# A change to a kernel

A Trainium2 kernel in Tile for eight cores. Each change is traced through the code before it is run; then its result is given, and at the end why.

## The inputs

From the reference program:

~~~python
kernel_name = 'mk_adaln_d1_jaxref_r8_7c7725'
~~~

The reference program's inputs, by name, type and shape, before any split over the cores:

~~~text
L0_attn_x: bfloat16 [8, 256, 256]
L0_attn_W_qkv: bfloat16 [8192, 256]
L0_attn_W_z: bfloat16 [4096, 256]
L0_attn_W_b: bfloat16 [32, 256]
L0_attn_W_a: bfloat16 [32, 256]
L0_attn_conv_w: bfloat16 [8192, 1, 4]
L0_attn_dt_bias: bfloat16 [32]
L0_attn_A_log: bfloat16 [32]
L0_attn_norm_w: bfloat16 [128]
L0_attn_W_out: bfloat16 [256, 4096]
L0_ffn_gate_w: bfloat16 [16, 256]
L0_ffn_W1: bfloat16 [16, 176, 256]
L0_ffn_W2: bfloat16 [16, 256, 176]
L0_ffn_W3: bfloat16 [16, 176, 256]
L0_ffn_Ws1: bfloat16 [352, 256]
L0_ffn_Ws2: bfloat16 [256, 352]
L0_ffn_Ws3: bfloat16 [352, 256]
L0_c: bfloat16 [8, 256]
L0_wmod: bfloat16 [256, 1536]
~~~

## The kernel

This version passes the check below.

~~~python
import concourse.bass as bass
import concourse.tile as tile
from concourse import mybir
from concourse.kernels.custom_comms.mesh import tile_mesh_allgather_device, tile_mesh_alltoall_device
BF = mybir.dt.bfloat16
F32 = mybir.dt.float32
ALU = mybir.AluOpType
ACT = mybir.ActivationFunctionType
ALL = ("core_a", "core_b", "hbm")
GROUPS = [list(range(8))]
P = 128
NB = 8
BLK = 396
VTB = 10
def input_shard_spec():
    return {
        "L0_attn_x": (ALL, None, None),
        "L0_attn_W_z": (ALL, None),
        "L0_attn_W_b": (ALL, None),
        "L0_attn_W_a": (ALL, None),
        "L0_attn_dt_bias": (ALL,),
        "L0_attn_A_log": (ALL,),
        "L0_attn_W_out": (None, ALL),
        "L0_ffn_W1": (ALL, None, None),
        "L0_ffn_W2": (ALL, None, None),
        "L0_ffn_W3": (ALL, None, None),
        "L0_ffn_Ws1": (ALL, None),
        "L0_ffn_Ws2": (None, ALL),
        "L0_ffn_Ws3": (ALL, None),
        "L0_c": (ALL, None),
    }
def kernel(tc, ins, outs):
    nc = tc.nc
    out = outs[0]
    V, S, G, PE, SY = nc.vector, nc.scalar, nc.gpsimd, nc.tensor, nc.sync
    pid = SY.partition_id()
    import contextlib
    with contextlib.ExitStack() as st:
        cp = st.enter_context(tc.tile_pool(name="const", bufs=1))
        wp = st.enter_context(tc.tile_pool(name="wts", bufs=1))
        big = st.enter_context(tc.tile_pool(name="big", bufs=1))
        wk = st.enter_context(tc.tile_pool(name="work", bufs=2))
        sm = st.enter_context(tc.tile_pool(name="small", bufs=4))
        ps = st.enter_context(tc.psum_pool(name="ps", bufs=1))
        dr = st.enter_context(tc.tile_pool(name="dr", bufs=1, space=bass.MemoryType.DRAM))
        prep_cm = tc.tile_pool(name="prep", bufs=1)
        pp_ = prep_cm.__enter__()
        def pst(shape, dt, tag, bufs):
            return ps.tile(shape, dt, tag=tag, bufs=bufs, name="ps_" + tag)
        def psA(dt=F32, n=512):
            return pst([P, n], dt, "A", 3)
        def psB(dt=F32, n=512):
            return pst([P, n], dt, "B", 4)
        def psC(dt=F32, n=512):
            return pst([P, n], dt, "C", 1)
        def bc(ap, n):
            return ap.unsqueeze(len(ap.shape)).to_broadcast([*ap.shape, n])
        def tt(eng, o, a, b, op):
            return eng.tensor_tensor(out=o, in0=a, in1=b, op=op)
        cT = cp.tile([P, 2], BF, name="cT")
        S.dma_start(out=cT[:], in_=ins["L0_c"][0].rearrange("(k p) -> p k", p=P))
        wmod = pp_.tile([P, 2, 1536], BF, name="wmod")
        wmv = ins["L0_wmod"].rearrange("(k p) n -> p k n", p=P)
        S.dma_start(out=wmod[:, :, 0:512], in_=wmv[:, :, 0:512])
        x_sb = cp.tile([P, 2, 256], BF, name="x_sb")
        SY.dma_start(out=x_sb[:], in_=ins["L0_attn_x"][0].rearrange("(k p) d -> p k d", p=P))
        zw = sm.tile([P, 1], F32, name="zw", bufs=1)
        V.memset(zw[:], 0.0)
        S.activation(out=zw[:], in_=zw[:], func=ACT.Tanh)
        wqn = pp_.tile([P, 8, 256], BF, name="wqn")
        cwn = cp.tile([P, 8, 4], BF, name="cwn")
        Wq = ins["L0_attn_W_qkv"]
        Cw = ins["L0_attn_conv_w"]
        for base, n, m in ((2048, 256, 2), (0, 256, 0), (4096, 512, 4)):
            k = n // P
            SY.dma_start(out=wqn[:, m : m + k, :], in_=Wq[bass.ds(pid * n + base, n), :].rearrange("(m p) h -> p m h", p=P))
            SY.dma_start(out=cwn[:, m : m + k, :], in_=Cw[bass.ds(pid * n + base, n), :, :].rearrange("(m p) o j -> p m (o j)", p=P))
        nab = pp_.tile([24, 256], BF, name="nab")
        SY.dma_start(out=nab[0:4, :], in_=ins["L0_attn_W_b"][:, :])
        SY.dma_start(out=nab[4:8, :], in_=ins["L0_attn_W_a"][:, :])
        SY.dma_start(out=nab[8:24, :], in_=ins["L0_ffn_gate_w"][:, :])
        bias8 = cp.tile([P, 8], BF, name="bias8")
        V.memset(bias8[:], 0.0)
        SY.dma_start(out=bias8[:, 4:8], in_=ins["L0_attn_dt_bias"][:].unsqueeze(0).to_broadcast([P, 4]))
        alog = cp.tile([P, 4], BF, name="alog")
        SY.dma_start(out=alog[:], in_=ins["L0_attn_A_log"][:].unsqueeze(0).to_broadcast([P, 4]))
        nw = cp.tile([P, 1], BF, name="nw")
        SY.dma_start(out=nw[:], in_=ins["L0_attn_norm_w"][:].unsqueeze(1))
        wzn = pp_.tile([P, 4, 256], BF, name="wzn")
        SY.dma_start(out=wzn[:], in_=ins["L0_attn_W_z"].rearrange("(m p) h -> p m h", p=P))
        won = pp_.tile([P, 2, 512], BF, name="won")
        SY.dma_start(out=won[:], in_=ins["L0_attn_W_out"].rearrange("(m p) h -> p m h", p=P))
        SY.dma_start(out=wmod[:, :, 512:1536], in_=wmv[:, :, 512:1536])
        w13n = []
        for wname, sname in (("L0_ffn_W1", "L0_ffn_Ws1"), ("L0_ffn_W3", "L0_ffn_Ws3")):
            t = pp_.tile([P, 4, 256], BF, name="n" + wname)
            w = ins[wname].rearrange("e i d -> (e i) d")
            s = ins[sname]
            SY.dma_start(out=t[:, 0:2, :], in_=w[0:256, :].rearrange("(m p) d -> p m d", p=P))
            SY.dma_start(out=t[0:96, 2, :], in_=w[256:352, :])
            SY.dma_start(out=t[96:128, 2, :], in_=s[0:32, :])
            SY.dma_start(out=t[0:12, 3, :], in_=s[32:44, :])
            w13n.append(t)
        w2n = pp_.tile([P, 2, BLK], BF, name="w2n")
        for e in range(2):
            SY.dma_start(out=w2n[:, :, 176 * e : 176 * e + 176], in_=ins["L0_ffn_W2"][e].rearrange("(k p) i -> p k i", p=P))
        SY.dma_start(out=w2n[:, :, 352:396], in_=ins["L0_ffn_Ws2"].rearrange("(k p) i -> p k i", p=P))
        idf = cp.tile([P, P], F32, name="idf")
        G.memset(idf[:], 1.0)
        G.affine_select(out=idf[:], in_=idf[:], pattern=[[-1, P]], compare_op=ALU.is_equal, fill=0.0, base=0, channel_multiplier=1)
        ident = cp.tile([P, P], BF, name="ident")
        V.tensor_copy(out=ident[:], in_=idf[:])
        triu = cp.tile([P, P], F32, name="triu")
        G.memset(triu[:], 1.0)
        G.affine_select(out=triu[:], in_=triu[:], pattern=[[1, P]], compare_op=ALU.is_ge, fill=0.0, base=0, channel_multiplier=-1)
        mneg = cp.tile([P, P], BF, name="mneg")
        V.tensor_scalar(out=mneg[:], in0=triu[:], scalar1=-1.0, scalar2=1e30, op0=ALU.add, op1=ALU.mult)
        selid = cp.tile([P, 32], BF, name="selid")
        tt(V, selid[:], ident[:, 0:32], ident[:, 32:64], ALU.add)
        tt(V, selid[:], selid[:], ident[:, 64:96], ALU.add)
        ones1 = cp.tile([P, 1], BF, name="ones1")
        V.memset(ones1[:], 1.0)
        cneg = cp.tile([P, 32], F32, name="cneg")
        V.memset(cneg[:], -0.5)
        cpos = cp.tile([P, 32], F32, name="cpos")
        V.memset(cpos[:], 0.5)
        th_c = sm.tile([P, 2], F32, name="th_c")
        S.activation(out=th_c[:], in_=cT[:], func=ACT.Tanh, scale=0.5)
        sc_c = sm.tile([P, 2], F32, name="sc_c")
        V.scalar_tensor_tensor(out=sc_c[:], in0=th_c[:], scalar=1.0, in1=cT[:], op0=ALU.add, op1=ALU.mult)
        csil = cp.tile([P, 2, 2, P], BF, name="csil")
        V.tensor_scalar(out=csil[:, 0], in0=bc(sc_c[:], P), scalar1=0.5, scalar2=None, op0=ALU.mult)
        V.scalar_tensor_tensor(out=csil[:, 1], in0=bc(sc_c[:], P), scalar=0.5, in1=csil[:, 0], op0=ALU.mult, op1=ALU.subtract)
        modB = cp.tile([P, 4, 256], F32, name="modB")
        def modmm(i):
            pm = psA()
            for k in range(4):
                PE.matmul(pm[:], lhsT=csil[:, k // 2, k % 2, :], rhs=wmod[:, k % 2, 512 * i : 512 * i + 512], start=k == 0, stop=k == 3)
            return pm
        def modpart(i):
            pm = modmm(i)
            S.copy(out=modB[:, 2 * i - 2 : 2 * i, :].rearrange("p a b -> p (a b)"), in_=pm[:])
        def plus1(i):
            V.tensor_scalar_add(out=modB[:, i, :], in0=modB[:, i, :], scalar1=1.0)
        def gatesign(i):
            sg = sm.tile([P, 256], F32, name="f256", bufs=4)
            V.tensor_scalar(out=sg[:], in0=modB[:, i, :], scalar1=0.0, scalar2=2.0, op0=ALU.is_ge, op1=ALU.mult)
            ab = sm.tile([P, 256], F32, name="f256", bufs=4)
            V.scalar_tensor_tensor(out=ab[:], in0=modB[:, i, :], scalar=-1.0, in1=modB[:, i, :], op0=ALU.mult, op1=ALU.max)
            V.tensor_scalar(out=modB[:, i, :], in0=ab[:], scalar1=0.25, scalar2=None, op0=ALU.max)
            V.scalar_tensor_tensor(out=modB[:, i, :], in0=sg[:], scalar=-1.0, in1=modB[:, i, :], op0=ALU.add, op1=ALU.mult)
        def ln_stats(src):
            st6 = sm.tile([P, 6], F32, name="st6")
            V.bn_stats(out=st6[:], in_=src)
            mv = sm.tile([P, 2], F32, name="mv")
            V.bn_aggr(out=mv[:], in_=st6[:])
            ve = sm.tile([P, 1], F32, name="ve")
            V.tensor_scalar_add(out=ve[:], in0=mv[:, 1:2], scalar1=1e-5)
            rs = sm.tile([P, 1], F32, name="rs")
            tt(G, rs[:], ve[:], cneg[:, 0:1], ALU.pow)
            return mv, rs
        def ln_norm(src, mv, rs):
            t1 = sm.tile([P, 256], F32, name="f256", bufs=4)
            V.tensor_scalar(out=t1[:], in0=src, scalar1=mv[:, 0:1], scalar2=rs[:], op0=ALU.subtract, op1=ALU.mult)
            return t1
        xn = [ln_norm(x_sb[:, k, :], *ln_stats(x_sb[:, k, :])) for k in range(2)]
        pm0 = modmm(0)
        hT = cp.tile([P, 2, 260], BF, name="hT")
        V.memset(hT[:, :, 0:4], 0.0)
        for k in range(2):
            t2 = sm.tile([P, 256], F32, name="f256", bufs=4)
            V.scalar_tensor_tensor(out=t2[:], in0=pm0[:, 256:512], scalar=1.0, in1=xn[k][:], op0=ALU.add, op1=ALU.mult)
            hb = sm.tile([P, 256], BF, name="hb", bufs=2)
            tt(V, hb[:], pm0[:, 0:256], t2[:], ALU.add)
            pt = psC(BF, 256)
            for d in range(2):
                PE.transpose(pt[:, P * d : P * d + P], hb[:, P * d : P * d + P], ident[:])
            hcp = V.tensor_copy(out=hT[:, :, 4 + P * k : 4 + P * k + P], in_=pt[:].rearrange("p (d t) -> p d t", d=2))
        hA = big.tile([P, NB, 520], BF, name="hA")
        tile_mesh_allgather_device(tc, hA[:], hT[:].rearrange("p d t -> p (d t)"), "R p f -> S p R f", replica_groups=GROUPS)
        hAv = hA[:].rearrange("p b (d t) -> p b d t", d=2)
        WTs = [wp.tile([P, 2, 4, 512], BF, name=f"WT{i}", tag=f"WT{i}") for i in range(2)]
        def wt(d, j, m):
            return WTs[m // 4][:, d, j, P * (m % 4) : P * (m % 4) + P]
        DG = {}
        def dgprep(m):
            DG[m] = pp_.tile([P, 4, P], BF, name="dg", bufs=6)
            tt(G, DG[m][:], ident[:].unsqueeze(1).to_broadcast([P, 4, P]), bc(cwn[:, m, :], P), ALU.mult)
        def wtprep(m):
            dg = DG[m]
            for d in range(2):
                pw = psB()
                PE.matmul(pw[:], lhsT=wqn[:, m, P * d : P * d + P], rhs=dg[:].rearrange("p a b -> p (a b)"), start=True, stop=True)
                o = WTs[m // 4][:, d, :, P * (m % 4) : P * (m % 4) + P]
                i_ = pw[:].rearrange("p (j c) -> p j c", j=4)
                if d and m in (2, 3):
                    V.tensor_copy(out=o, in_=i_)
                else:
                    S.copy(out=o, in_=i_)
        with tc.issue_after(hcp.ins):
            for m in (2, 3):
                dgprep(m)
                wtprep(m)
            for m in (0, 1, 4, 5, 6, 7):
                dgprep(m)
        L = {}
        Es = [big.tile([P, 32, 130], BF, name=f"E{c}", tag=f"E{c}") for c in range(2)]
        with tc.issue_after(hcp.ins):
            for c in range(2):
                G.memset(Es[c][:, :, 0:1], 0.0)
            for n in ("T32d", "T32t"):
                L[n, 0] = L[n, 1] = big.tile([P, 32, P], BF, name=n)
                G.memset(L[n, 0][:], 0.0)
        wab = wp.tile([P, 2, 24], BF, name="wab")
        pt = psC(BF, 48)
        for d in range(2):
            PE.transpose(pt[:, 24 * d : 24 * d + 24], nab[:, P * d : P * d + P], ident[0:24, 0:24])
        V.tensor_copy(out=wab[:], in_=pt[:].rearrange("p (d c) -> p d c", d=2))
        def weave(*lists):
            items = []
            for li, l in enumerate(lists):
                for i, f in enumerate(l):
                    items.append(((i + 0.5) / len(l), li, f))
            items.sort(key=lambda t: (t[0], t[1]))
            for _, _, f in items:
                f()
        def skew(n, stages):
            steps = []
            last = max(d for d, _ in stages)
            for t in range(n + last):
                for d, fn in sorted(stages, key=lambda s: -s[0]):
                    if 0 <= t - d < n:
                        steps.append(lambda fn=fn, b=t - d: fn(b))
            return steps
        expA = cp.tile([P, 4], F32, name="expA")
        xab = cp.tile([P, 16, 8], F32, name="xab")
        xabs = cp.tile([P, 16, 8], F32, name="xabs")
        l1 = cp.tile([P, 16, 8], F32, name="l1")
        lnb = cp.tile([P, 16, 4], F32, name="lnb")
        ld = cp.tile([P, 16, 4], F32, name="ld")
        gh = cp.tile([P, 2, 2, 32], F32, name="gh")
        sc2 = cp.tile([P, 2, 32], F32, name="sc2")
        gm = cp.tile([P, 32], F32, name="gm")
        rows = cp.tile([P, 2, 2, 3, 32], BF, name="rows")
        r1 = cp.tile([P, 2, 2, 32], F32, name="r1")
        gT = cp.tile([96, 2, 2, P], BF, name="gT")
        def gate_logits():
            S.activation(out=expA[:], in_=alog[:], func=ACT.Exp)
            pab = psC(F32, 128)
            for c in range(2):
                for b in range(NB):
                    i = (c * 8 + b) * 8
                    for d in range(2):
                        PE.matmul(pab[:, i : i + 8], lhsT=hAv[:, b, d, 4 + P * c : 4 + P * c + P], rhs=wab[:, d, 0:8], start=d == 0, stop=d == 1)
            tt(V, xab[:], pab[:].rearrange("p (i j) -> p i j", j=8), bias8[:].unsqueeze(1).to_broadcast([P, 16, 8]), ALU.add)
            S.activation(out=xabs[:], in_=xab[:], func=ACT.Abs)
            S.activation(out=xabs[:], in_=xabs[:], func=ACT.Exp, scale=-1.0)
            S.activation(out=l1[:], in_=xabs[:], func=ACT.Ln, bias=1.0)
            V.scalar_tensor_tensor(out=lnb[:], in0=xab[:, :, 0:4], scalar=0.0, in1=l1[:, :, 0:4], op0=ALU.min, op1=ALU.subtract)
            V.scalar_tensor_tensor(out=ld[:], in0=xab[:, :, 4:8], scalar=0.0, in1=l1[:, :, 4:8], op0=ALU.max, op1=ALU.add)
            V.scalar_tensor_tensor(out=ld[:], in0=ld[:], scalar=-1.0, in1=expA[:].unsqueeze(1).to_broadcast([P, 16, 4]), op0=ALU.mult, op1=ALU.mult)
        def gate_cumsum():
            pg = psC(F32, 64)
            PE.matmul(pg[:], lhsT=triu[:], rhs=ld[:].rearrange("p i j -> p (i j)"), start=True, stop=True)
            ldv = ld[:].rearrange("p (c b) j -> p c (b j)", c=2)
            lnbv = lnb[:].rearrange("p (c b) j -> p c (b j)", c=2)
            V.tensor_copy(out=gh[:, :, 0, :], in_=pg[:].rearrange("p (c u) -> p c u", c=2))
            tt(V, gh[:, :, 1, :], lnbv, gh[:, :, 0, :], ALU.subtract)
            tt(V, gm[:], gh[:, 1, 0, :], ldv[:, 1, :], ALU.subtract)
            S.activation(out=sc2[:, 0, :], in_=gm[:], func=ACT.Exp)
            S.activation(out=sc2[:, 1, :], in_=gh[:, 1, 0, :], func=ACT.Exp)
            V.tensor_copy(out=rows[:, :, :, 0, :], in_=gh[:])
            tt(V, r1[:], gh[:], rows[:, :, :, 0, :], ALU.subtract)
            V.tensor_copy(out=rows[:, :, :, 1, :], in_=r1[:])
            tt(V, r1[:], r1[:], rows[:, :, :, 1, :], ALU.subtract)
            V.tensor_copy(out=rows[:, :, :, 2, :], in_=r1[:])
            V.tensor_scalar(out=sc2[:], in0=sc2[:], scalar1=-1.0, scalar2=None, op0=ALU.mult)
        def gate_rows():
            pt = psC(BF, 512)
            for c in range(2):
                for w in range(2):
                    i = (c * 2 + w) * P
                    PE.transpose(pt[0:96, i : i + P], rows[:, c, w, :, :].rearrange("p a b -> p (a b)"), ident[:])
            V.tensor_copy(out=gT[:], in_=pt[0:96, :].rearrange("p (c w t) -> p c w t", c=2, w=2))
        WzT = wp.tile([P, 2, 512], BF, name="WzT")
        WoT = wp.tile([P, 4, 256], BF, name="WoT")
        nwf = cp.tile([P, 1], F32, name="nwf")
        WX = 4 * BLK + 1024
        wx = dr.tile([NB, P, WX], BF, name="wx")
        w2l = big.tile([96, 256], BF, name="w2l")
        def expert_prep():
            wxm = pp_.tile([P, WX], BF, name="wxm")
            G.memset(wxm[:, 4 * BLK + 768 :], 0.0)
            for w in range(2):
                for d in range(2):
                    pt = psA(BF, 512)
                    for k in range(4):
                        r = P if k < 3 else 12
                        PE.transpose(pt[:, P * k : P * k + r], w13n[w][0:r, k, P * d : P * d + P], ident[0:r, 0:r])
                    o = (2 * w + d) * BLK
                    S.copy(out=wxm[:, o : o + BLK], in_=pt[:, 0:BLK])
            for k in range(4):
                r = P if k < 3 else 12
                pt = psA(BF, 256)
                for d in range(2):
                    PE.transpose(pt[0:r, P * d : P * d + P], w2n[:, d, P * k : P * k + r], ident[:])
                o = 4 * BLK + 256 * k
                S.copy(out=wxm[0:r, o : o + 256], in_=pt[0:r, :])
            tile_mesh_allgather_device(tc, wx[:], wxm[:], "R p f -> S R p f", replica_groups=GROUPS)
            SY.dma_start(out=w2l[:], in_=wx[:, 0:12, 4 * BLK + 768 :])
        def proj_prep():
            for i in (1, 2):
                modpart(i)
            for d in range(2):
                pt = psA(BF, 512)
                for m in range(4):
                    PE.transpose(pt[:, P * m : P * m + P], wzn[:, m, P * d : P * d + P], ident[:])
                S.copy(out=WzT[:, d, :], in_=pt[:])
            G.tensor_scalar(out=nwf[:], in0=nw[:], scalar1=11.313708498984761, scalar2=None, op0=ALU.mult)
            for d in range(2):
                pt = psA(BF, 512)
                for m in range(4):
                    PE.transpose(pt[:, P * m : P * m + P], won[:, d, P * m : P * m + P], ident[:])
                S.activation(out=WoT[:, :, P * d : P * d + P], in_=pt[:].rearrange("p (m c) -> p m c", m=4), func=ACT.Copy, scale=nwf[:])
        def open_late():
            prep_cm.__exit__(None, None, None)
            late_ = st.enter_context(tc.tile_pool(name="late", bufs=1, reuse_waits="tile"))
            L["late"] = late_
            L["Kw"] = late_.tile([P, 32, P], BF, name="Kw")
            L["Sst"] = late_.tile([P, 32, P], BF, name="Sst")
        class Ph:
            pass
        PH = []
        for c in range(2):
            ph = Ph()
            ph.c, ph.off, ph.E = c, 4 + P * c, Es[c]
            ph.Vt = [None] * NB
            PH.append(ph)
        def decay(ph, b):
            c = ph.c
            pe = psB()
            PE.matmul(pe[:], lhsT=ident[:], rhs=mneg[:].unsqueeze(1).to_broadcast([P, 4, P]), start=True, stop=False)
            for j in range(4):
                u = 4 * b + j
                o = pe[:, P * j : P * j + P]
                PE.matmul(o, lhsT=selid[0:96, u : u + 1].to_broadcast([96, P]), rhs=gT[:, c, 0, :], start=False, stop=False)
                PE.matmul(o, lhsT=gT[:, c, 1, :], rhs=selid[0:96, u : u + 1].to_broadcast([96, P]), start=False, stop=j == 3)
            S.activation(out=ph.E[:, 4 * b : 4 * b + 4, 1:129], in_=pe[:].rearrange("p (j t) -> p j t", j=4), func=ACT.Exp)
        FIRST = {}
        def qk_steps(ph):
            off = ph.off
            ph.n2 = sm.tile([P, 8, 2], F32, name="n2", bufs=2)
            ph.ninv = sm.tile([P, 8, 2], F32, name="ninv", bufs=2)
            ph.inv = sm.tile([P, 8, 2], F32, name="inv", bufs=2)
            ph.nn = sm.tile([P, 8, 2], F32, name="nn_", bufs=2)
            ph.ks, ph.qs = [None, None], [None, None]
            pns = {}
            def proj(bh, kh, w):
                lst = (ph.ks, ph.qs)[w]
                if lst[bh] is None:
                    lst[bh] = big.tile([P, 2, 512], BF, name="kq"[w] + "T", bufs=4 - w)
                    if w == 0:
                        pns[bh] = psC(F32, 8)
                m = 2 + kh if w == 0 else kh
                pp = psA()
                for j in range(4):
                    for d in range(2):
                        mm = PE.matmul(
                            pp[:], lhsT=wt(d, j, m),
                            rhs=hAv[:, 4 * bh : 4 * bh + 4, d, off - 3 + j : off - 3 + j + P],
                            start=j == 0 and d == 0, stop=j == 3 and d == 1,
                        )
                FIRST.setdefault("k", mm)
                if w == 0:
                    S.copy(out=lst[bh][:, kh, :], in_=pp[:])
                    ksq = wk.tile([P, 512], BF, name="ksq", bufs=2)
                    if ph.c:
                        S.activation(out=ksq[:], in_=lst[bh][:, kh, :], func=ACT.Square)
                    else:
                        tt(V, ksq[:], lst[bh][:, kh, :], lst[bh][:, kh, :], ALU.mult)
                    for b in range(4):
                        PE.matmul(pns[bh][:, 2 * b + kh : 2 * b + kh + 1], lhsT=ksq[:, P * b : P * b + P], rhs=ones1[:], start=True, stop=True)
                else:
                    S.activation(out=lst[bh][:, kh, :], in_=pp[:], func=ACT.Copy, scale=-1.0)
            def norms(bh):
                sl = slice(4 * bh, 4 * bh + 4)
                V.tensor_scalar(out=ph.n2[:, sl, :], in0=pns[bh][:].rearrange("p (b k) -> p b k", k=2), scalar1=1e-24, scalar2=None, op0=ALU.max)
                V.reciprocal(out=ph.inv[:, sl, :], in_=ph.n2[:, sl, :])
                V.tensor_scalar(out=ph.ninv[:, sl, :], in0=ph.inv[:, sl, :], scalar1=-1.0, scalar2=None, op0=ALU.mult)
                tt(G, ph.nn[:, sl, :], ph.n2[:, sl, :], cpos[:, 0:8].rearrange("p (b k) -> p b k", k=2), ALU.pow)
            ksteps, qsteps = [], []
            for bh in range(2):
                for kh in range(2):
                    ksteps.append(lambda bh=bh, kh=kh: proj(bh, kh, 0))
                    qsteps.append(lambda bh=bh, kh=kh: proj(bh, kh, 1))
                ksteps.append(lambda bh=bh: norms(bh))
            return ksteps, qsteps
        def kq_alloc(ph):
            ph.AT = big.tile([P, 32, P], BF, name=f"AT{ph.c}", tag=f"AT{ph.c}")
            ph.el = big.tile([P, 32], BF, name="el", bufs=2)
        def gram(ph, b, w):
            k_, r_ = ph.ks[b // 4], (ph.ks, ph.qs)[w][b // 4]
            q = slice(P * (b % 4), P * (b % 4) + P)
            pk = psC(F32, 256) if ph.c and w else psB(F32, 256)
            for kh in range(2):
                PE.matmul(pk[:, P * kh : P * kh + P], lhsT=k_[:, kh, q], rhs=r_[:, kh, q], start=True, stop=True)
            KQ = wk.tile([P, 2, P], BF, name="KQ", bufs=3)
            if (ph.c, w) != (1, 0):
                tt(V, KQ[:], pk[:].rearrange("p (k t) -> p k t", k=2), bc(ph.ninv[:, b, :], P), ALU.mult)
                return KQ
            for kh in range(2):
                S.activation(out=KQ[:, kh], in_=pk[:, P * kh : P * kh + P], func=ACT.Copy, scale=ph.ninv[:, b, kh : kh + 1])
            return KQ
        def kkmat(ph, b):
            KQ = gram(ph, b, 0)
            us = slice(4 * b, 4 * b + 4)
            tt(G if ph.c else V, ph.AT[:, us, :].rearrange("p (k q) t -> p k q t", k=2), KQ[:].unsqueeze(2).to_broadcast([P, 2, 2, P]), ph.E[:, us, 0:P].rearrange("p (k q) t -> p k q t", k=2), ALU.mult)
            if ph.c == 0:
                V.tensor_copy(out=ph.el[:, us], in_=ph.E[:, us, 128])
        def kqmat(ph, b):
            KQ = gram(ph, b, 1)
            p_o = ph.E[:, 4 * b : 4 * b + 4, 1 : P + 1].rearrange("p (k q) t -> p k q t", k=2)
            tt(G, p_o, KQ[:].unsqueeze(2).to_broadcast([P, 2, 2, P]), p_o, ALU.mult)
        def elim_steps(ph):
            AT = ph.AT
            s = {}
            X = V
            def ext(r):
                if r == 0:
                    s["Ad"] = big.tile([P, 32, 32], BF, name="Ad", tag=f"y{ph.c}")
                    s["AU"] = big.tile([P, 32, 32], BF, name="AU", bufs=2)
                q = slice(32 * r, 32 * r + 32)
                V.tensor_copy(out=s["Ad"][q, :, :], in_=AT[q, :, q])
                G.memset(AT[q, :, q], 0.0)
            def turn():
                V.transpose(out=s["AU"][:], in_=s["Ad"][:].rearrange("p u t -> p t u"))
                s["TU"] = big.tile([P, 32, 32], F32, name="TU", tag=f"y{ph.c}")
                s["tmp"] = big.tile([P, 256], F32, name="elim", bufs=2)
                s["TB"] = s["AU"]
            def init():
                X.tensor_copy(out=s["TU"][:], in_=s["AU"][:])
            def colsplit(j, h):
                n = 31 - j
                w = (j + 1 - h) // 2
                if w == 0:
                    return None
                cs = slice(h, j, 2)
                return n, w, cs, s["tmp"][:, 128 * h : 128 * h + n * w].rearrange("p (n w) -> p n w", n=n)
            def mulh(j, h):
                if (a := colsplit(j, h)) is not None:
                    n, w, cs, t = a
                    tt(V, t, bc(s["AU"][:, j + 1 :, j], w), s["TU"][:, j, cs].unsqueeze(1).to_broadcast([P, n, w]), ALU.mult)
            def addh(j, h):
                if (a := colsplit(j, h)) is not None:
                    n, w, cs, t = a
                    tt(V, s["TU"][:, j + 1 :, cs], s["TU"][:, j + 1 :, cs], t, ALU.add)
            def mul(j):
                n, w = 31 - j, j
                tt(X, s["tmp"][:, 0 : n * w].rearrange("p (n w) -> p n w", n=n), bc(s["AU"][:, j + 1 :, j], w), s["TU"][:, j, 0:w].unsqueeze(1).to_broadcast([P, n, w]), ALU.mult)
            def add(j):
                n, w = 31 - j, j
                tt(X, s["TU"][:, j + 1 :, 0:w], s["TU"][:, j + 1 :, 0:w], s["tmp"][:, 0 : n * w].rearrange("p (n w) -> p n w", n=n), ALU.add)
            def fin():
                TB = s["TB"]
                X.tensor_copy(out=TB[:], in_=s["TU"][:])
                s["fin"] = X.memset(TB[:].rearrange("p a b -> p (a b)")[:, 0:1024:33], 1.0)
            def back(w):
                if w == 0:
                    s["TC"] = big.tile([P, 2, 32, 32], BF, name="TC", tag=f"y{ph.c}")
                TB, TC = s["TB"], s["TC"]
                if w == 0:
                    V.transpose(out=TC[:, 0].rearrange("p u c -> p c u"), in_=TB[:].rearrange("p t c -> p c t"))
                else:
                    V.transpose(out=TC[:, 1].rearrange("p u t -> p t u"), in_=TB[:])
                T = L["T32d" if w == 0 else "T32t", ph.c]
                for r in range(4):
                    q = slice(32 * r, 32 * r + 32)
                    if w == 0:
                        V.tensor_copy(out=T[q, :, q], in_=TC[q, w])
                    else:
                        s["bk"] = V.tensor_copy(out=T[q, :, q], in_=TC[q, w])
            steps = [lambda r=r: ext(r) for r in range(4)] + [turn, init]
            for j in range(1, 31):
                steps += [lambda j=j, h=h, f=f: f(j, h) for f in (mulh, addh) for h in range(2)]
            steps += [fin]
            return steps, [lambda w=w: back(w) for w in range(2)], s
        def vproj(ph, b):
            pv = psA()
            for j in range(4):
                for d in range(2):
                    PE.matmul(pv[:], lhsT=hAv[:, b, d, ph.off - 3 + j : ph.off - 3 + j + P], rhs=WTs[1][:, d, j, :], start=j == 0 and d == 0, stop=j == 3 and d == 1)
            if ph.c == 0:
                if b % 4 == 0:
                    ph.vw = wk.tile([P, 4, 4, P], BF, name="vw", tag="wb", bufs=2)
                Vt = ph.vw[:, b % 4]
            else:
                Vt = L["late"].tile([P, 4, P], BF, name="Vt", bufs=8)[:]
            ph.Vt[b] = Vt
            for kh in range(2):
                if ph.c and kh:
                    V.tensor_scalar(out=Vt[:, 2 * kh : 2 * kh + 2, :].rearrange("p q t -> p (q t)"), in0=pv[:, 256 * kh : 256 * kh + 256], scalar1=ph.nn[:, b, kh : kh + 1], scalar2=None, op0=ALU.mult)
                    continue
                S.activation(out=Vt[:, 2 * kh : 2 * kh + 2, :].rearrange("p q t -> p (q t)"), in_=pv[:, 256 * kh : 256 * kh + 256], func=ACT.Copy, scale=ph.nn[:, b, kh : kh + 1])
        def kwmat(ph, b):
            if b % 2:
                return
            iel = sm.tile([P, 8], F32, name="iel", bufs=2)
            tt(V, iel[:].rearrange("p (i q) -> p i q", q=2), ph.el[:, 4 * b : 4 * b + 8].rearrange("p (i q) -> p i q", q=2), bc(ph.inv[:, b : b + 2, :].rearrange("p b k -> p (b k)"), 2), ALU.mult)
            pt = psA(BF, 512)
            for i in range(4):
                q = (b + i // 2) % 4
                PE.transpose(pt[:, P * i : P * i + P], ph.ks[b // 4][:, i % 2, P * q : P * q + P], ident[:])
            kr = wk.tile([P, 512], BF, name="kr")
            S.copy(out=kr[:], in_=pt[:])
            for i in range(2):
                tt(G, L["Kw"][:, 4 * b + 4 * i : 4 * b + 4 * i + 4, :].rearrange("p (k q) d -> p k q d", k=2), kr[:, 256 * i : 256 * i + 256].rearrange("p (k d) -> p k d", k=2).unsqueeze(2).to_broadcast([P, 2, 2, P]), bc(iel[:, 4 * i : 4 * i + 4].rearrange("p (k q) -> p k q", k=2), P), ALU.mult)
        def attn_steps(ph):
            c, E, AT = ph.c, ph.E, ph.AT
            Sst = L["Sst"]
            T32d, T32t = L["T32d", c], L["T32t", c]
            T = {}
            def four(b, fn, pre=None, chain=False):
                p4 = psA() if chain and c == 1 and b > 3 else psB()
                if pre is not None:
                    PE.matmul(p4[:], lhsT=ident[:], rhs=pre, start=True, stop=False)
                for j in range(4):
                    u = 4 * b + j
                    o = p4[:, P * j : P * j + P]
                    prs = fn(j, u)
                    for i, (l, r) in enumerate(prs):
                        mm = PE.matmul(o, lhsT=l, rhs=r, start=pre is None and i == 0, stop=(i == len(prs) - 1) and (pre is None or j == 3))
                FIRST.setdefault("chain", mm)
                return p4
            def evac(eng, name, p4, add=None, bufs=2):
                t = wk.tile([P, 4, P], BF, name=name, bufs=bufs)
                fl = t[:].rearrange("p a b -> p (a b)")
                if add is not None:
                    tt(V, fl, p4[:], add.rearrange("p a b -> p (a b)"), ALU.add)
                elif eng is S:
                    S.copy(out=fl, in_=p4[:])
                else:
                    V.tensor_copy(out=fl, in_=p4[:])
                return t
            def s0(b):
                T["NN", b] = evac(S, "NN", four(b, lambda j, u: [(AT[:, u, :], T32d[:, u, :])], chain=True))
                T["NNT", b] = evac(V if c and b < 4 else S, "NNT", four(b, lambda j, u: [(T32d[:, u, :], AT[:, u, :])], chain=True))
            def s1(b):
                NN, NNT = T["NN", b], T["NNT", b]
                us = slice(4 * b, 4 * b + 4)
                T["N2", b] = evac(S, "N2", four(b, lambda j, u: [(NNT[:, j, :], NN[:, j, :])]))
                T["M1", b] = evac(V, "M1", four(b, lambda j, u: [(NN[:, j, :], T32t[:, u, :])]), add=T32t[:, us, :])
            def s2(b):
                N2, M1 = T["N2", b], T["M1", b]
                p4 = four(b, lambda j, u: [(N2[:, j, :], M1[:, j, :])])
                T["TT", b] = AT[:, 4 * b : 4 * b + 4, :]
                tt(V, T["TT", b].rearrange("p a b -> p (a b)"), p4[:], M1[:].rearrange("p a b -> p (a b)"), ALU.add)
            def s2q(b):
                T["tq", b] = []
                for kh in range(2):
                    pq = psA() if kh else psB()
                    for w in range(2):
                        PE.matmul(pq[:, 256 * w : 256 * w + 256], lhsT=(ph.ks, ph.qs)[w][b // 4][:, kh, P * (b % 4) : P * (b % 4) + P], rhs=Sst[:, 4 * b + 2 * kh : 4 * b + 2 * kh + 2, :], start=True, stop=True)
                    tq = wk.tile([P, 2, 2, P], BF, name="tq", bufs=4)
                    tt(V, tq[:], pq[:].rearrange("p (w q t) -> p w q t", w=2, q=2), bc(sc2[:, :, 4 * b + 2 * kh : 4 * b + 2 * kh + 2], P), ALU.mult)
                    T["tq", b].append(tq)
            def s2z(b):
                pz = psC() if c == 1 and 2 <= b < 6 else psA()
                for d in range(2):
                    PE.matmul(pz[:], lhsT=hAv[:, b, d, ph.off : ph.off + P], rhs=WzT[:, d, :], start=d == 0, stop=d == 1)
                sz = wk.tile([P, 512], BF, name="sz", bufs=3)
                S.activation(out=sz[:], in_=pz[:], func=ACT.Silu)
                T["sz", b] = sz
            def s3(b):
                TT = T["TT", b]
                us = slice(4 * b, 4 * b + 4)
                Vt = ph.Vt[b]
                if c == 1:
                    tq = T["tq", b]
                    pd = four(b, lambda j, u: [(TT[:, j, :], Vt[:, j, :]), (TT[:, j, :], tq[j // 2][:, 0, j % 2, :])])
                else:
                    pd = four(b, lambda j, u: [(TT[:, j, :], Vt[:, j, :])])
                T["dl", b] = evac(V if c == 0 and b >= 5 else S, "dl", pd)
            def s4(b):
                us = slice(4 * b, 4 * b + 4)
                dl = T["dl", b]
                if c == 0:
                    po = four(b, lambda j, u: [(E[:, u, 1 : P + 1], dl[:, j, :])])
                else:
                    tq = T["tq", b]
                    po = four(b, lambda j, u: [(E[:, u, 1 : P + 1], dl[:, j, :]), (ident[:], tq[j // 2][:, 1, j % 2, :])])
                ssq = sm.tile([P, 4], F32, name="ssq")
                for j in range(4):
                    junk = wk.tile([P, P], BF, name="junk", bufs=2)
                    S.activation(out=junk[:], in_=po[:, P * j : P * j + P], func=ACT.Square, accum_out=ssq[:, j : j + 1])
                og = wk.tile([P, 4, P], BF, name="og", bufs=3)
                tt(V, og[:].rearrange("p a b -> p (a b)"), po[:], T["sz", b][:], ALU.mult)
                T["og", b] = og
                rr = sm.tile([P, 4], F32, name="rr")
                G.tensor_scalar(out=rr[:], in0=ssq[:], scalar1=128e-6, scalar2=None, op0=ALU.add)
                rp = sm.tile([P, 4], F32, name="rp")
                tt(G, rp[:], rr[:], cneg[:, 0:4], ALU.pow)
                dg = wk.tile([P, 4, P], BF, name="dgr", bufs=3)
                tt(G, dg[:], ident[:].unsqueeze(1).to_broadcast([P, 4, P]), bc(rp[:], P), ALU.mult)
                T["dg", b] = dg
                if c == 0:
                    pS = four(b, lambda j, u: [(L["Kw"][:, u, :], dl[:, j, :])])
                    if b >= 4:
                        V.tensor_copy(out=Sst[:, us, :].rearrange("p a b -> p (a b)"), in_=pS[:])
                    else:
                        S.copy(out=Sst[:, us, :].rearrange("p a b -> p (a b)"), in_=pS[:])
            def s5(b):
                og, dg = T["og", b], T["dg", b]
                T["ogT", b] = evac(S, "ogT", four(b, lambda j, u: [(og[:, j, :], dg[:, j, :])]))
            def s6(b):
                ogT = T["ogT", b]
                if b == 0:
                    ph.ysend = big.tile([P, NB, 256], BF, name="ysend", tag="y0")
                py = psA(F32, 256)
                for j in range(4):
                    PE.matmul(py[:], lhsT=ogT[:, j, :], rhs=WoT[:, j, :], start=j == 0, stop=j == 3)
                S.copy(out=ph.ysend[:, b, :], in_=py[:])
            return s0, s1, s2, s3, s4, s5, s6, s2z, s2q
        def a2a(ph):
            ph.yrecv = big.tile([P, NB, 256], BF, name="yrecv", tag="y1")
            tile_mesh_alltoall_device(tc, ph.yrecv[:], ph.ysend[:], replica_groups=GROUPS)
        def ffn_steps(ph, wts=None):
            c = ph.c
            f = {}
            psX = psB if wts else psA
            def head():
                py = psA(F32, 256)
                for r in range(NB):
                    PE.matmul(py[:], lhsT=ident[:], rhs=ph.yrecv[:, r, :], start=r == 0, stop=r == NB - 1)
                x1 = sm.tile([P, 256], F32, name="x1", bufs=2)
                f["x1"] = x1
                tt(V, x1[:], py[:], modB[:, 0, :], ALU.mult)
                tt(V, x1[:], x1[:], x_sb[:, c, :], ALU.add)
                f["st"] = ln_stats(x1[:])
            def headb():
                x1 = f["x1"]
                mv, rs = f["st"]
                t1 = sm.tile([P, 256], F32, name="f256", bufs=4)
                V.scalar_tensor_tensor(out=t1[:], in0=x1[:], scalar=mv[:, 0:1], in1=modB[:, 2, :], op0=ALU.subtract, op1=ALU.mult)
                h2 = sm.tile([P, 2, 256], BF, name="h2", bufs=1)
                V.scalar_tensor_tensor(out=h2[:, 0, :], in0=t1[:], scalar=rs[:], in1=modB[:, 1, :], op0=ALU.mult, op1=ALU.add)
                h2f = sm.tile([P, 256], F32, name="f256", bufs=4)
                V.scalar_tensor_tensor(out=h2f[:], in0=t1[:], scalar=rs[:], in1=modB[:, 1, :], op0=ALU.mult, op1=ALU.add)
                tt(V, h2[:, 1, :], h2f[:], h2[:, 0, :], ALU.subtract)
                f["h2"] = h2
            def head2():
                h2 = f["h2"]
                h2T = sm.tile([P, 4, P], BF, name="h2T", bufs=1)
                for w in range(2):
                    pt = psA(BF, 256)
                    for d in range(2):
                        PE.transpose(pt[:, P * d : P * d + P], h2[:, w, P * d : P * d + P], ident[:])
                    o = h2T[:, 2 * w : 2 * w + 2, :].rearrange("p a b -> p (a b)")
                    if w and c == 0:
                        V.tensor_copy(out=o, in_=pt[:])
                    else:
                        S.copy(out=o, in_=pt[:])
                f["h2T"] = h2T
            def route():
                h2T = f["h2T"]
                pl = psB(F32, 16)
                for d in range(4):
                    PE.matmul(pl[:], lhsT=h2T[:, d, :], rhs=wab[:, d % 2, 8:24], start=d == 0, stop=d == 3)
                sc = sm.tile([P, 16], F32, name="sc", bufs=2)
                S.activation(out=sc[:], in_=pl[:], func=ACT.Tanh, scale=0.5)
                V.tensor_scalar(out=sc[:], in0=sc[:], scalar1=0.5, scalar2=0.5, op0=ALU.mult, op1=ALU.add)
                gs = sm.tile([P, 8], F32, name="gs", bufs=2)
                V.memset(gs[:], -1.0)
                V.tensor_reduce(out=gs[:, 0:4], in_=sc[:].rearrange("p (g e) -> p g e", g=4), axis=mybir.AxisListType.X, op=ALU.max)
                g8 = sm.tile([P, 8], F32, name="g8", bufs=2)
                V.max(out=g8[:], in_=gs[:])
                mk = sm.tile([P, 16], F32, name="mk", bufs=2)
                V.scalar_tensor_tensor(out=mk[:].rearrange("p (g e) -> p g e", g=4), in0=bc(gs[:, 0:4], 4), scalar=g8[:, 1:2], in1=sc[:].rearrange("p (g e) -> p g e", g=4), op0=ALU.is_ge, op1=ALU.mult)
                t8 = sm.tile([P, 8], F32, name="t8", bufs=2)
                V.max(out=t8[:], in_=mk[:])
                cw_ = sm.tile([P, 16], F32, name="cw_", bufs=2)
                V.scalar_tensor_tensor(out=cw_[:], in0=mk[:], scalar=t8[:, 3:4], in1=sc[:], op0=ALU.is_ge, op1=ALU.mult)
                ws = sm.tile([P, 1], F32, name="ws", bufs=2)
                V.tensor_reduce(out=ws[:], in_=cw_[:], axis=mybir.AxisListType.X, op=ALU.add)
                wr = sm.tile([P, 1], F32, name="wr", bufs=2)
                V.reciprocal(out=wr[:], in_=ws[:])
                comb = sm.tile([P, 16], F32, name="comb", bufs=2)
                V.tensor_scalar(out=comb[:], in0=cw_[:], scalar1=wr[:], scalar2=None, op0=ALU.mult)
                f["comb"] = comb
                f["glo"] = sm.tile([P, NB, 12], BF, name="glo", bufs=2)
            def yalloc():
                f["yo"] = psC(F32, 256)
            def load(r):
                if wts is not None:
                    return
                wb = wk.tile([P, 4 * BLK + 768], BF, name="wb", tag="wb", bufs=2)
                SY.dma_start(out=wb[:], in_=wx[r, :, 0 : 4 * BLK + 768])
                f["wb", r] = wb[:, 0 : 4 * BLK].rearrange("p (w d i) -> p w d i", w=2, d=2)
                f["wb2", r] = wb[:, 4 * BLK :].rearrange("p (k n) -> p k n", k=3)
            def f0(r):
                h2T, comb = f["h2T"], f["comb"]
                wb = wts[0][r] if wts else f["wb", r]
                gt = wk.tile([P, BLK], BF, name="gt")
                p1 = psA(F32, BLK)
                p3 = psX(F32, BLK)
                for w, pp in ((0, p1), (1, p3)):
                    for d in range(2):
                        PE.matmul(pp[:], lhsT=h2T[:, d, :], rhs=wb[:, w, d, :], start=d == 0, stop=d == 1)
                sl_ = wk.tile([P, BLK], BF, name="msl", bufs=2)
                S.activation(out=sl_[:], in_=p1[:], func=ACT.Silu)
                for a, z, s_ in ((0, 176, comb[:, 2 * r : 2 * r + 1]), (176, 352, comb[:, 2 * r + 1 : 2 * r + 2])):
                    V.scalar_tensor_tensor(out=gt[:, a:z], in0=p3[:, a:z], scalar=s_, in1=sl_[:, a:z], op0=ALU.mult, op1=ALU.mult)
                tt(V, gt[:, 352:396], p3[:, 352:396], sl_[:, 352:396], ALU.mult)
                V.tensor_copy(out=f["glo"][:, r, :], in_=gt[:, 384:396])
                f["gt", r] = gt
            def f1(r):
                gt = f["gt", r]
                pt = psX(BF, 384)
                for k in range(3):
                    PE.transpose(pt[:, P * k : P * k + P], gt[:, P * k : P * k + P], ident[:])
                gT_ = wk.tile([P, 3, P], BF, name="mgT")
                S.copy(out=gT_[:].rearrange("p a b -> p (a b)"), in_=pt[:])
                f["gT", r] = gT_
            def f2(r):
                gT_ = f["gT", r]
                wb2 = wts[1][r] if wts else f["wb2", r]
                for k in range(3):
                    PE.matmul(f["yo"][:], lhsT=gT_[:, k, :], rhs=wb2[:, k, :], start=r == 0 and k == 0, stop=False)
            def tail():
                yo, x1 = f["yo"], f["x1"]
                pt = psA(BF, 128)
                PE.transpose(pt[0:96, :], f["glo"][:].rearrange("p r i -> p (r i)"), ident[:])
                gl = sm.tile([96, P], BF, name="gl", bufs=2)
                S.copy(out=gl[:], in_=pt[0:96, :])
                PE.matmul(yo[:], lhsT=gl[:], rhs=w2l[:], start=False, stop=True)
                ob = sm.tile([P, 256], F32, name="f256", bufs=4)
                tt(V, ob[:], yo[:], modB[:, 3, :], ALU.mult)
                om = big.tile([P, 256], BF, name=f"om{c}")
                tt(V, om[:], ob[:], x1[:], ALU.add)
                ph.om = om
            def send():
                om = ph.om
                oa = L["late"].tile([P, NB, 256], BF, name="oa")
                tile_mesh_allgather_device(tc, oa[:], om[:], "R p f -> S p R f", replica_groups=GROUPS)
                SY.dma_start(out=out[:, P * c : P * c + P, :].rearrange("b t d -> t b d"), in_=oa[:])
            return (head, headb, head2, route, yalloc, f0, f1, f2, tail), send
        p0, p1_ = PH
        k0, q0 = qk_steps(p0)
        k1, q1 = qk_steps(p1_)
        gate_logits()
        gate_cumsum()
        gate_rows()
        for f in k0:
            f()
        kq_alloc(p0)
        for b in range(NB):
            decay(p0, b)
            kkmat(p0, b)
        el0, back0, sx = elim_steps(p0)
        for f in el0[:6]:
            f()
        el0 = el0[6:]
        kq_alloc(p1_)
        W = {m: (lambda m=m: wtprep(m)) for m in (0, 1, 4, 5, 6, 7)}
        kks = [[f for b in range(4 * h, 4 * h + 4) for f in (lambda b=b: decay(p1_, b), lambda b=b: kkmat(p1_, b))] for h in range(2)]
        with tc.manual_schedule(engines={mybir.EngineType.DVE}):
            weave(el0[:20], [k1[0], k1[1], W[0]])
            k1[2]()
            weave(el0[20:64], [W[1], k1[3], W[4], W[5], k1[4], W[6], W[7]])
            k1[5]()
            weave(el0[64:], [q0[0]] + kks[0] + [q0[1], expert_prep] + kks[1] + [proj_prep, q0[2], q0[3]])
            for f in back0:
                f()
        open_late()
        el1, back1, _ = elim_steps(p1_)
        A0, A1 = attn_steps(p0), attn_steps(p1_)
        wts = ([None] * 8, [None] * 8)
        def hold(pool, name, width, r13, r2):
            t = pool.tile([P, 32, width], BF, name=name + "w", tag=name)
            fl = t[:].rearrange("p a b -> p (a b)")
            o = 0
            for r in r13:
                wts[0][r] = fl[:, o : o + 4 * BLK].rearrange("p (w d i) -> p w d i", w=2, d=2)
                SY.dma_start(out=fl[:, o : o + 4 * BLK], in_=wx[r, :, 0 : 4 * BLK])
                o += 4 * BLK
            for r in r2:
                wts[1][r] = fl[:, o : o + 768].rearrange("p (k n) -> p k n", k=3)
                SY.dma_start(out=fl[:, o : o + 768], in_=wx[r, :, 4 * BLK : 4 * BLK + 768])
                o += 768
        kq1 = [lambda b=b: kqmat(p1_, b) for b in range(NB)]
        v1 = [lambda b=b: vproj(p1_, b) for b in range(NB)]
        v0 = [lambda b=b: vproj(p0, b) for b in range(NB)]
        kq0 = [lambda b=b: kqmat(p0, b) for b in range(NB)]
        fills = {
            0: [v0[0], kq0[0], v0[1], lambda: plus1(2), lambda: gatesign(0), lambda: gatesign(3)],
            1: [v0[2], kq0[1], kq0[2], v0[3]],
            2: [v0[4], kq0[3], kq0[4], v0[5]],
            3: [v0[6], kq0[5], kq0[6]],
            4: [v0[7], kq0[7]],
            5: [q1[0]],
            6: [q1[1]],
            7: [q1[2]],
            8: [q1[3], kq1[0], v1[0], kq1[1]],
            9: [v1[1], kq1[2], v1[2], kq1[3]],
            10: [v1[3], kq1[4], v1[4], kq1[5]],
            11: [v1[5], kq1[6], v1[6]],
            12: [v1[7], kq1[7]],
        }
        elim = el1[6:-1]
        (head, headb, head2, route, yalloc, f0, f1, f2, ftail), send0 = ffn_steps(p0, wts)
        f0at = {19: (0,), 20: (1,), 21: (2,)}
        eng = {mybir.EngineType.PE, mybir.EngineType.Activation, mybir.EngineType.DVE}
        with tc.manual_schedule(engines=eng):
            for t in range(24):
                ops = []
                if t == 1:
                    S.activation(out=zw[:], in_=zw[:], func=ACT.Silu)
                for A, base in ((A0, 0), (A1, 9)):
                    s0, s1, s2, s3, s4, s5, s6, s2z, s2q = A
                    for d, fn in ((7, s6), (6, s5), (4, s4), (3, s3), (3, s2z), (2, s2), (2, s2q if base else None), (1, s1), (0, s0)):
                        b = t - base - d
                        if fn is not None and 0 <= b < NB:
                            ops.append(lambda fn=fn, b=b: fn(b))
                nf = [lambda r=r: f0(r) for r in f0at.get(t, ())]
                nf += [lambda r=r: f2(r) for r in f0at.get(t - 2, ())]
                nf += [lambda r=r: f1(r) for r in f0at.get(t - 1, ())]
                if t < 4:
                    ops.append(lambda: kwmat(p0, 2 * t))
                if t == 0:
                    with tc.issue_after(sx["bk"].ins):
                        for f in el1[:6]:
                            f()
                ops2 = list(fills.get(t, ()))
                if t > 18:
                    ops2 = nf
                if t <= 7:
                    n = -(-len(elim) // (8 - t))
                    ex = elim[:n]
                    del elim[:n]
                    weave(ops, ops2, ex)
                else:
                    weave(ops, ops2)
                if t == 7:
                    el1[-1]()
                    back1[0]()
                if t == 8:
                    back1[1]()
                if t == 14:
                    a2a(p0)
                    hold(big, "AT0", P, (0, 1), (0,))
                    hold(big, "E0", 130, (2, 3), (1,))
                    hold(wp, "WT0", P, (4, 5), (2,))
                    hold(wp, "WT1", P, (6, 7), (3,))
                if t == 15:
                    head()
                if t == 16:
                    headb()
                if t == 17:
                    head2()
                if t == 18:
                    route()
                    yalloc()
                if t == 20:
                    hold(big, "AT1", P, (), (4, 5, 6, 7))
            a2a(p1_)
            (hd, hdb, hd2, rt, ya, g0, g1, g2, gtail), send1 = ffn_steps(p1_, wts)
            f0(3), f0(4), f1(3), f0(5), f1(4), f2(3)
            hd()
            f0(6), f1(5), f2(4)
            hdb()
            f0(7), f1(6), f2(5)
            hd2()
            rt()
            f1(7)
            g0(0)
            f2(6), f2(7)
            g0(1)
            ftail()
            ya()
            send0()
            g1(0)
            for r in range(2, NB + 2):
                for d, g in ((0, g0), (1, g1), (2, g2)):
                    if 0 <= r - d < NB:
                        g(r - d)
            gtail()
        send1()
~~~

## The check

Each version is built for the chip and then run in the instruction-level simulator with its race detector on. The run must end, and the outputs must be finite and agree with the reference within bounds. A version can fail by a data race, a semaphore race, a deadlock, NaN or inf, wrong values, a read of memory that it has not written, or a refusal by the build. The simulator fills memory that was never written with NaN and refuses most reads of bytes that still belong to an earlier tile. Tile gives a tile its slot at its first write; tiles of one tag take their slots in the order in which the code first writes them, while other ready work may be reordered; a deadlock over slots is found when the kernel is built.

## Change 1, to the kernel above

~~~diff
--- before.py
+++ after.py
@@ -600,7 +600,7 @@
                 rp = sm.tile([P, 4], F32, name="rp")
                 tt(G, rp[:], rr[:], cneg[:, 0:4], ALU.pow)
                 dg = wk.tile([P, 4, P], BF, name="dgr", bufs=3)
-                tt(G, dg[:], ident[:].unsqueeze(1).to_broadcast([P, 4, P]), bc(rp[:], P), ALU.mult)
+                tt(V if c and b > 5 else G, dg[:], ident[:].unsqueeze(1).to_broadcast([P, 4, P]), bc(rp[:], P), ALU.mult)
                 T["dg", b] = dg
                 if c == 0:
                     pS = four(b, lambda j, u: [(L["Kw"][:, u, :], dl[:, j, :])])
@@ -649,7 +649,7 @@
                 f["h2"] = h2
             def head2():
                 h2 = f["h2"]
-                h2T = sm.tile([P, 4, P], BF, name="h2T", bufs=1)
+                h2T = L["late"].tile([P, 4, P], BF, name="h2T", bufs=2)
                 for w in range(2):
                     pt = psA(BF, 256)
                     for d in range(2):
@@ -865,15 +865,17 @@
             (hd, hdb, hd2, rt, ya, g0, g1, g2, gtail), send1 = ffn_steps(p1_, wts)
             f0(3), f0(4), f1(3), f0(5), f1(4), f2(3)
             hd()
-            f0(6), f1(5), f2(4)
+            f1(5), f2(4)
             hdb()
-            f0(7), f1(6), f2(5)
+            f0(6)
             hd2()
+            f1(6), f2(5)
             rt()
-            f1(7)
+            f0(7)
             g0(0)
-            f2(6), f2(7)
+            f1(7), f2(6)
             g0(1)
+            f2(7)
             ftail()
             ya()
             send0()
~~~

### Trace

1. Hunks in order.
   - s4: the `dg` product moves from G to V when `c and b > 5`. It touches `ident`, `rp` and tag `dgr` (3 slots).
   - head2: `h2T` ([P,4,P] BF) leaves pool small (1 slot) for pool late (2 slots).
   - Ending: around `hd/hdb/hd2/rt/g0`, the calls to f0(6), f0(7), f1(6), f1(7), f2(5), f2(6) and f2(7) are re-ordered. They touch tags gt, mgT, msl, glo, comb and h2T, and PSUM tags A, B and C.

2. s4 on V, operands. `ident` is BF and broadcast over 4. `rp` is F32 [P,4] broadcast to [P,4,128]. Both lie in SBUF from partition 0, and the output is BF in SBUF. The Trainium skill warns of a Vector hang when two SBUF inputs start in different quadrants; both start in quadrant 0 here, and no PSUM operand is involved. The types are legal: `tt(V, x1[:], x1[:], x_sb[:, c, :], ALU.add)` already mixes F32 and BF on V.

3. s4 on V, ordering. The branch holds for b=6 and 7 of phase 1, at t = 9+4+6 = 19 and t = 20. V now waits for `tt(G, rp[:], rr[:], cneg[:, 0:4], ALU.pow)`. Can that wait close a cycle? G's pow needs `rr`, which needs `ssq`, written by four S Squares reading `po`. All of these are emitted before the V product. PE, S and V follow code order; G's two small operations depend only on earlier code. Neighbours on V: before it the `og` product, which needs `po` and `sz`; after it, since c is 1 and the Sst copy is skipped, the next step's work. Nothing that feeds `ssq` stands behind the new operation on V, so the wait ends.

4. Slots of `dgr`. Phase 1's b=6 takes the slot that b=3 held. s5(3) runs at t = 9+6... the table gives s5 distance 6... checked by the tuple `(6, s5)`: s5(3) is at t = 9+6+3 = 18, and dg(6) is at 19. dg(7) at t=20 follows s5(4) at 19. First writes stay in code order (5 on G at 18, 6 on V at 19). The release is emitted before the reuse, and Tile derives the cross-engine waits from the tile accesses.

5. h2T space. One tile is 4·128·2 = 1024 bytes, so late gains 2048 and small loses 1024. Late: Kw 8192, Sst 8192, Vt 8·1024 = 8192, oa 8·256·2 = 4096, h2T 2048; total 30720. Late opens after `prep_cm.__exit__`, where prep stood. Prep: wmod 6144, wqn 4096, nab 512, wzn 2048, won 2048, two w13n 4096, w2n 1584, dg 6·1024 = 6144, wxm 2608·2 = 5216; total 31888. Late stays below prep by 1168 bytes, so the peak that prep sets does not rise, and small shrinks. Space holds.

6. h2T in reused bytes. `L["late"]` is set by `open_late()` before the manual block that calls head2 at t=17, so the name exists. Could its bytes still be read as prep data, for instance wxm by the gather? The pool is opened with `reuse_waits="tile"`, so first writes wait for the old tiles' accessors. The gather of wxm must in any case finish before the `hold` loads of `wx` issued at t=14, which f0(0) needs, so waiting for it adds no cycle. head2 writes all four blocks (w=0,1 of two each) before route or f0 reads them.

7. Two live h2T tiles. In the new order hd2() (phase 1) comes before f0(7), which still reads phase 0's h2T. With one slot, S would wait in hd2 for a reader behind it. `bufs=2` gives phase 1 the second slot. The closures keep separate `f` dictionaries, so f0(7) reads phase 0's tile and g0 reads phase 1's. This is the point on which the re-order depends, and the moved allocation closes it.

8. Other tiles now live together. rt() also precedes f0(7). `comb` has bufs=2, one per phase; so have `glo`, `x1` and the routing temporaries. f0(7) writes phase 0's glo row 7 before ftail reads it; phase 1's glo is first written in g0(0), in its own slot. h2 has one slot, but phase 0's h2 was last read at t=17.

9. gt (2 slots), by hand. f0(3), f0(4), f1(3), f0(5), f1(4), f2(3), as before. f0(6) takes the slot of gt(4), read by f1(4): emitted. f0(7) takes gt(5)'s, read by f1(5) after hd: emitted. g0(0) takes gt(6)'s; f1(6) comes after hd2: emitted. g0(1) takes gt(7)'s; f1(7) directly precedes f2(6) and g0(1): emitted. Then g0(2) takes g0(0)'s, read by g1(0). No wait points forward.

10. mgT (2 slots). f1(5) takes gT(3)'s, after f2(3). f1(6) takes gT(4)'s, after f2(4). f1(7) takes gT(5)'s; f2(5) stands after hd2, earlier. g1(0) takes gT(6)'s; f2(6) precedes g0(1). g1(1) at r=2 takes gT(7)'s; f2(7) precedes ftail. g1(2) at r=3 takes phase 1's gT(0), read by g2(0) at r=2. The chain is clear to the last trip, r=9.

11. PSUM. Tags A and B: every tile of f0, f1, hd, hd2 and rt is read by S or V within the same function, so each slot is released by earlier code. Tag C holds `yo` across f2(0) to ftail. Does anything else take C between? s2z uses C only up to t=17 and gram up to t=12; phase 1's yo is first written by g2(0), after ftail's read. The order on yo is r = 0..7 then tail with `stop=True`, and `start` only at r=0, so the re-order leaves the accumulation intact: f2(3), f2(4), f2(5), f2(6), f2(7).

12. Each moved read has its producer: f1(6) after f0(6), f1(7) after f0(7), f2(5) after f1(5), f2(6) after f1(6), f2(7) after f1(7), g0(0) after rt. The counts are complete: no index of 3..7 is dropped or doubled. Weights for f2(4..7) come from `hold(big, "AT1", ...)` at t=20; the last reader of TT there is s3(7) at t=19.

13. Weighing. No fault is met. The riskiest access is f0(7)'s read of phase 0's h2T after hd2 has written phase 1's; `L["late"].tile([P, 4, P], BF, name="h2T", bufs=2)` closes it, and late's 30720 bytes fit in prep's 31888. The forecast is that the version passes; the remaining doubt is the pool reuse code that is not printed.

Verdict before the run: it passes the check (chance of passing: 90 in 100).

### Result

The version passed the check.

## Why change 1 passed

A near version deadlocked:

~~~text
concourse.bass_interp.DeadlockException: Deadlock detected!
Tile h2T_3420 (needed by I-3424, InstTensorCopy from kernel.py::661) is waiting for a slot of tag 'h2T' (without tag= or offset=, a tile's tag is its name) of pool 'small' (bufs=1); all of that tag's slots are held by h2T_3006.
If the tiles on a line above must be live at the same time, raise bufs= for their tag or give some of them another tag.
Core 0, ins I-3428, InstTensorCopy from kernel.py::661 deadlocked waiting for instruction I-3424, InstTensorCopy from kernel.py::661 to start in instruction I-3428
[cut]
~~~

From that version to this one:

~~~diff
--- before.py
+++ after.py
@@ -650,5 +650,5 @@
             def head2():
                 h2 = f["h2"]
-                h2T = sm.tile([P, 4, P], BF, name="h2T", bufs=1)
+                h2T = L["late"].tile([P, 4, P], BF, name="h2T", bufs=2)
                 for w in range(2):
                     pt = psA(BF, 256)
~~~

The riskiest place is phase 1's `h2T`. The third hunk puts `hd2()` and `rt()` ahead of `f0(7)`, and `f0(7)` still reads phase 0's `h2T` in its matmuls. Two tiles must therefore live at once. `h2T = L["late"].tile([P, 4, P], BF, name="h2T", bufs=2)` gives each phase its own slot.

The near version differs only in that line: pool small, `bufs=1`. Its message says h2T_3420, needed by I-3424, waits while h2T_3006 holds the only slot; I-3428 waits for I-3424 to start. The message does not print the rest of the ring. Likely it is this: the slot is freed only after `f0(7)`'s matmuls, which stand on PE behind `rt()`'s matmuls, which read the new `h2T`. `manual_schedule` with `eng` keeps PE, Activation and DVE in code order, so nothing can step aside.

The kernel before the change had the same single slot, protected by its order: `f0(7), f1(6), f2(5)` came before `hd2()`.

The deciding rule, from the message and code: tiles live together need as many slots. The late pool's 30,720 bytes also stay under prep's 31,888, if late occupies prep's place.

On a chip. No chip run of this version is shown, and a pass in the simulator leaves that open.

The trace in hindsight. The forecast was right. Step 7 decided it: "With one slot, S would wait in hd2 for a reader behind it" agrees with the near version's message, which shows the copy in `head2` waiting for the held slot; that the reader stands behind it follows from the code. The recounts of steps 4, 5, 9, 10, 11 and 12 agree with the code. Steps 5 and 6 rest partly on unprinted pool code, namely the placement of late over prep and `reuse_waits="tile"`. The pass settles, for the simulator, that doubt and the doubt over the `dg` product on V.

To carry over. When calls are re-ordered in a hand-scheduled block so that a later phase's producer precedes an earlier phase's last reader, count the live tiles of each shared tag against its `bufs`.
